# A change to a kernel

A Trainium2 kernel in raw Bass. Each change is traced through the code before it is run; then its result is given, and at the end why.

## The inputs

The reference program's inputs, by name, type and shape:

~~~text
x: float32 [128, 32, 512]
cond_512: float32 [128, 64]
L0_cond_weights: float32 [4, 32, 32, 3]
L0_cond_biases: float32 [4, 32]
L0_cond_mod_w: float32 [4, 32, 64]
L0_cond_mod_b: float32 [4, 32]
L0_ffn_W: float32 [512, 512]
L0_ffn_bias: float32 [512]
L0_ffn_A: float32 [16, 16, 512]
L0_ffn_Bf: float32 [16, 512, 16]
L0_ffn_coeffs: float32 [16]
L0_ffn_scales: float32 [16]
L1_cond_weights: float32 [4, 32, 32, 3]
L1_cond_biases: float32 [4, 32]
L1_cond_mod_w: float32 [4, 32, 64]
L1_cond_mod_b: float32 [4, 32]
L1_ffn_W_base: float32 [512, 512]
L1_ffn_b_base: float32 [512]
L1_ffn_W_router: float32 [8, 512]
L1_ffn_lora_A: float32 [8, 16, 512]
L1_ffn_lora_B: float32 [8, 512, 16]
L2_cond_weights: float32 [4, 32, 32, 3]
L2_cond_biases: float32 [4, 32]
L2_cond_mod_w: float32 [4, 32, 64]
L2_cond_mod_b: float32 [4, 32]
L2_ffn_gate: float32 [8, 16]
L2_ffn_kernel: float32 [512, 512]
L2_ffn_bias: float32 [512]
L2_ffn_lora_A: float32 [16, 32, 512]
L2_ffn_lora_B: float32 [16, 512, 32]
L2_ffn_lora_A_shared: float32 [32, 512]
L2_ffn_lora_B_shared: float32 [512, 32]
L3_cond_weights: float32 [4, 32, 32, 3]
L3_cond_biases: float32 [4, 32]
L3_cond_mod_w: float32 [4, 32, 64]
L3_cond_mod_b: float32 [4, 32]
L3_ffn_W_up: float32 [512, 512]
L3_ffn_gate_w: float32 [4, 512]
L3_ffn_expert_bias: float32 [4]
L3_ffn_lora_A: float32 [4, 8, 512]
L3_ffn_lora_B: float32 [4, 512, 8]
~~~

## The kernel

This version passes the check below. Parts that the changes do not touch are left out, as marked.

~~~python
from contextlib import ExitStack
import numpy as np
import concourse.bass as bass
from concourse import mybir
SAMPLES, CH, LEN = 128, 32, 512
LAYERS, CONVS, TAPS, STYLE = 4, 4, 3, 64
P = 128
ROWS = P // CH
GROUP = ROWS * ROWS
GROUPS = SAMPLES // GROUP
ITERS = GROUPS // 2
KB = LEN // P
HALO = LEN + 2
E1, R1 = 8, 16
R2 = 32
E3, R3 = 4, 8
SCALE = 1.0 / float(np.sqrt(CH * TAPS ** 2))
EPS = 1e-08
Z1 = E1 * R1 + 2 * E1
Z23 = 2 * R2
LORA1_SCALE = 2.0
LOWEST = -3.0e38
F32 = mybir.dt.float32
F32R = mybir.dt.float32r
PASSES = ((0, 0), (0, 1), (1, 0))
ALU = mybir.AluOpType
ACT = mybir.ActivationFunctionType
AX = mybir.AxisListType
T_A, T_A2, T_B, T_B2, T_S = 0, CONVS, CONVS + 1, CONVS + 2, CONVS + 4
T_E = T_S + 1
KINDS = T_E + 4
GF = 2 * ROWS
RAW, TAPS_V, GHOSTS = 2 * TAPS - 1, 2 * TAPS + 2, 2
PAIRS_V = ((3, 0), (1, 1), (5, -1))
PAD = 2
ON_ACT, ON_DVE = (0, 2), (1, 3)
DOWN = (
    ((0, 0),), ((0, 1), (1, 1), (2, 0)), ((1, 0), (2, 1)),
    ((0, 1), (1, 0)), ((0, 0), (1, 1), (2, 1)), ((2, 0),),
)
DOWN_FACTORS = (0.125, 0.375)
def product_tiles(pe, banks, keep, l):
    for s, at, first, count in (*((t, CH * t, 0, TAPS) for t in range(TAPS)),
                                (TAPS, RAW * CH, TAPS - 1, 1), (TAPS + 1, (RAW + 1) * CH, 0, 1)):
        for d in range(ROWS):
            for r in range(ROWS):
                rows, c = slice(CH * r, CH * (r + 1)), (r + d) % ROWS
                last = pe.matmul(banks[r][CH * c:CH * (c + 1), at:at + count * CH], keep["up"][rows, l, s],
                                 keep["w2s"][rows, (r + c) % ROWS, first * CH:(first + count) * CH],
                                 start=(s == 0), stop=True, skip_group_check=True)
    return last
def conv0_tiles(pe, banks, keep, l):
    for t in range(TAPS):
        for d in range(ROWS):
            for r in range(ROWS):
                rows, c = slice(CH * r, CH * (r + 1)), (r + d) % ROWS
                last = pe.matmul(banks[r][CH * c:CH * (c + 1)], keep["cw"][rows, 0, l, t],
                                 keep["xs"][rows, (r + c) % ROWS, t:t + LEN],
                                 start=(t == 0), stop=(t == TAPS - 1), skip_group_check=True)
    return last
def conv2_tiles(pe, banks, keep, u):
    steps = [(tap, 2, 0, PAD + shift, LEN, 0) for tap, shift in PAIRS_V]
    steps += [(TAPS_V, 1, 0, PAD, 1, 0), (TAPS_V + 1, 1, 1, PAD + LEN - 1, 1, LEN - 1)]
    steps += [(0, 1, 1, PAD + 2, LEN, 0), (TAPS_V - 1, 1, 0, PAD - 2, LEN, 0)]
    for i, (tap, count, parity, start, length, at) in enumerate(steps):
        for d in range(2):
            for r in range(ROWS):
# ... lines 68 to 73 left out
    return last
def down_tiles(pe, banks, keep, l, u):
    for t in range(TAPS):
        for d in range(ROWS):
            for h in range(2):
                rows, c = slice(2 * CH * h, 2 * CH * (h + 1)), (2 * h + d) % ROWS
                a = (2 * u + h - c) % ROWS
                last = pe.matmul(banks[2 * u + h][CH * a:CH * (a + 1)], keep["down"][rows, l, t],
                                 keep["y2"][u][rows, c, t:t + LEN],
                                 start=(t == 0), stop=(t == TAPS - 1), skip_group_check=True)
    return last
def setup_program(nc, ctx, io, keep, scratch):
    def sb(name, shape, dt=F32):
        return ctx.enter_context(nc.sbuf_tensor(name, shape, dt))
    def sem(name):
        return ctx.enter_context(nc.semaphore(name))
    LK = LAYERS * CONVS
    GR = GROUPS * ROWS
# ... lines 92 to 99 left out
    SIDES = (0, 1, 3, 2, 2)
# ... lines 101 to 106 left out
    BIASES = LAYERS * 3 * 2 * GR
# ... lines 108 to 112 left out
    DN = LAYERS * TAPS * CH
# ... lines 114 to 137 left out
    bank_a, bank_b = keep["bank_a"], keep["bank_b"]
# ... lines 139 to 148 left out
    mod_done, mod_ready, square_ready, var_done, var_ready, root_ready, chain, a_ready, table_ready = (
        sem(n) for n in ("mod_done", "mod_ready", "square_ready", "var_done", "var_ready",
                         "root_ready", "chain", "a_ready", "table_ready"))
# ... lines 152 to 171 left out
    def column(kind, r):
        return table[:, 0, 0, kind, r:r + 1]
    with nc.Block() as block:
        @block.sync
        def _(sp):
            for name, dst, src in (
                ("cond", cond[:], io["cond"]), ("cond_v", cond_v[:], io["cond_v"]), ("mod_w", mod_w[:], io["mod_w"]), ("mod_b", mod_b[:], io["mod_b"]),
                ("cw", cw[:], io["cw"]), ("conv_b", conv_b[:], io["conv_b"]),
            ):
                sp.dma_start(dst, src).then_inc(loaded[name], 16)
            for b in range(ROWS):
                sp.dma_start(keep["x_in"][:, b], io["x"][0][:, b]).then_inc(keep["x_loaded"][b], 16)
            for name, dst, src in (("coeffs", coeffs[:], io["coeffs"]), ("scales", scales[:], io["scales"]),
                                   ("b0", b0, io["b0"]), ("a0", a0, io["a0"])):
                sp.dma_start(dst, src).then_inc(loaded[name], 16)
            sp.wait_ge(square_ready, 1)
            sp.wait_ge(scale_ready, 1)
            for name, dst, src in (("a1", a1, io["a1"][:, :, 0:P]), ("b1", b1, io["b1"])):
                sp.dma_start(dst, src).then_inc(loaded[name], 16)
            sp.wait_ge(keep["c0_done"], 1)
            for name, dst, src in (("ob", keep["ob"][:], io["ob"]), ("w0", w0[:], io["w"][:, 0]), ("w2", w2[:], io["w"][:, 2]), ("b2", b2[:], io["b2"]), ("a2", a2[:], io["a2"])):
                sp.dma_start(dst, src).then_inc(loaded[name], 16)
            sp.wait_ge(keep["xb_ready"], ROWS)
            for b in range(ROWS):
                sp.dma_start(keep["x_in"][:, b], io["x"][1][:, b]).then_inc(keep["x_loaded"][b], 16)
            sp.wait_ge(w2_ready, KB)
            sp.dma_start(scratch["w2"], w2[:]).then_inc(w2_out, 16)
            for name, eff, i, done, out in (("b2", b2eff, 0, b2_hi, b2_out), ("b2", b2eff, 1, b2_lo, b2_out),
                                            ("a2", a2eff, 0, a2_hi, keep["a2_out"]),
                                            ("a2", a2eff, 1, a2_lo, keep["a2_out"])):
                sp.wait_ge(done, 2)
                for h in range(2):
                    sp.dma_start(scratch[name][i, 4 * h:4 * h + 4].rearrange("b r n -> (b r) n"),
                                 eff[i][:, h].bitcast(F32)).then_inc(out[2 * i + h], 16)
            for s in b2_out:
                sp.wait_ge(s, 16)
            sp.wait_ge(w2_out, 16)
        @block.scalar
        def _(act):
# ... lines 211 to 227 left out
            for dst, src in (
                (keep["ident"][:], io["ident"]), (keep["iota"][:], io["iota"]),
                (keep["eb3"][:], io["eb3"]), (keep["cb3"][:], io["cb3"]),
            ):
                act.dma_start(dst, src).then_inc(kept, 16)
                n += 1
            act.wait_ge(var_ready, 1)
            a.activation(root[:], var[:], ACT.Sqrt).then_inc(root_ready, 1)
            def products(n):
                act.wait_ge(keep["pr_done"], n + 1)
                if n:
                    act.wait_ge(keep["wv_ready"], n)
                for r in range(ROWS):
                    a.activation(raw_v[:, r, 1:RAW + 1].rearrange("p k o -> p (k o)"), bank_a[r][:, 0:RAW * CH],
                                 ACT.Copy).then_inc(keep["raw_ready"], 1)
                    a.activation(wv[:, r, TAPS_V:].rearrange("p k o -> p (k o)"),
                                 bank_a[r][:, RAW * CH:(RAW + GHOSTS) * CH], ACT.Copy).then_inc(keep["ghosts_ready"], 1)
            def evacuate_2(u):
                scale, bank = (T_A + 2, T_A2)[u], (bank_b, bank_a)[u]
                act.wait_ge(keep["c2_done"], u + 1)
                for r in ON_ACT:
                    a.activation(y2[u][:, r, 1:LEN + 1], bank[r][:], ACT.Identity, bias=column(T_B2 + u, r),
                                 scale=column(scale, r)).then_inc(keep["y2_act"], 1)
            products(0)
            act.wait_ge(keep["c0_done"], 1)
            act.wait_ge(a_ready, 1)
            for r in ON_ACT:
                a.activation(y0[:, r, PAD:PAD + LEN], bank_b[r][:], ACT.Identity, bias=column(T_B, r),
                             scale=column(T_A, r)).then_inc(keep["y0_act"], 1)
            act.wait_ge(bias_done, 1)
            for i in range(2):
                a.activation(bias_2[:, 2 * i:2 * i + 2].rearrange("p l k u f -> p (l k u f)"),
                             bank_a[i][:, 0:2 * 3 * 2 * GR], ACT.Copy).then_inc(bias_copied, 1)
            for p in range(KB):
                act.wait_ge(w0_done, p + 1)
                a.activation(w0_add[:, p], w0_ps[p][:], ACT.Copy).then_inc(w0_copied, 1)
            act.wait_ge(table_ready, 1)
            evacuate_2(0)
            evacuate_2(1)
            act.wait_ge(w0_ready, KB)
            for h in range(2):
                act.wait_ge(b2_done, h + 1)
                a.activation(b2eff[0][:, h], b2_ps[h][:], ACT.Copy).then_inc(b2_hi, 1)
            products(1)
            act.wait_ge(blocks, 2 * TAPS)
            for g in range(ROWS):
                rows = slice(CH * g, CH * (g + 1))
                ins = a.activation(keep["down"][rows], w_dn[rows, :, TAPS * (g % 2):TAPS * (g % 2 + 1)], ACT.Copy)
            ins.then_inc(down_ready, 1)
            for name, raw, hi, *_ in small:
                act.wait_ge(loaded[name], 16 * (len(PASSES) if name == "b3" else 1))
                a.activation(hi, raw, ACT.Copy).then_inc(small_hi, 1)
            for h in range(2):
                act.wait_ge(a2_done, h + 1)
                a.activation(a2eff[0][:, h], a2_ps[h][:], ACT.Copy).then_inc(a2_hi, 1)
            act.wait_ge(kept, 16 * n)
        @block.gpsimd
        def _(pool):
            g = nc.gpsimd
            def scaled_weights(n):
                if n:
                    pool.wait_ge(keep["pr_done"], n)
                g.tensor_tensor(w2s[:], cw[:, 2, 0].rearrange("p t o -> p (t o)").unsqueeze(1)
                                .broadcast_to((P, ROWS, TAPS * CH)),
                                table[:, 0, 0, T_A + 1, ROWS * n:ROWS * (n + 1)].unsqueeze(2)
                                .broadcast_to((P, ROWS, TAPS * CH)), ALU.mult).then_inc(keep["w2s_ready"], 1)
            def scaled_input(n):
                for b in range(ROWS):
                    pool.wait_ge(keep["x_loaded"][b], 16 * (n + 1))
                    g.tensor_tensor(xs[:, b, 1:LEN + 1], keep["x_in"][:, b],
                                    column(T_S, ROWS * n + b).broadcast_to((P, LEN)),
                                    ALU.mult).then_inc(keep["xs_ready"], 1)
            def blurred(n):
                pool.wait_ge(keep["raw_ready"], ROWS * (n + 1))
                for i, (src, dst, at) in enumerate(((raw_v, sum_v[0], 1), (sum_v[0], sum_v[1], 1), (sum_v[1], wv, 0))):
                    if i:
                        pool.wait_ge(keep["v_sums"], 2 * n + i)
                    count = RAW + 1 + i
                    ins = g.tensor_tensor(dst[:, :, at:at + count].rearrange("p r k o -> p r (k o)"),
                                          src[:, :, 0:count].rearrange("p r k o -> p r (k o)"),
                                          src[:, :, 1:count + 1].rearrange("p r k o -> p r (k o)"), ALU.add)
                    ins.then_inc(keep["v_sums"] if i < 2 else keep["wv_ready"], 1)
            pool.wait_ge(loaded["cw"], 16)
            pool.wait_ge(scale_ready, 1)
            scaled_weights(0)
            pool.wait_ge(pads_zero, 1)
            scaled_input(0)
            pool.wait_ge(loaded["coeffs"], 16)
            pool.wait_ge(loaded["scales"], 16)
            pool.wait_ge(loaded["b0"], 16)
            g.tensor_tensor(mix[:], coeffs[:], scales[:], ALU.mult).then_inc(mix_done, 1)
            pool.wait_ge(mix_done, 1)
            for kk in range(2):
                g.tensor_tensor(b0[:, kk], b0[:, kk], mix[:, kk:kk + 1].broadcast_to((P, LEN)),
                                ALU.mult).then_inc(b0_ready, 1)
            blurred(0)
            pool.wait_ge(loaded["gate"], 16)
            pool.wait_ge(loaded["delta"], 16)
            for kk in range(4):
                g.tensor_tensor(gmat[:, kk], gate_t[:, kk].unsqueeze(2).broadcast_to((P, 8, R2)),
                                delta[:].unsqueeze(1).broadcast_to((P, 8, R2)), ALU.mult).then_inc(gm_ready, 1)
            pool.wait_ge(loaded["ob"], 16)
            for b in range(ROWS):
                g.tensor_tensor(x[:, b], keep["x_in"][:, b], keep["ob"][:, 0], ALU.add).then_inc(keep["xb_ready"], 1)
            scaled_weights(1)
            pool.wait_ge(loaded["w0"], 16)
            for p in range(KB):
                pool.wait_ge(w0_copied, p + 1)
                g.tensor_tensor(w0[:, p], w0_add[:, p], w0[:, p], ALU.add).then_inc(w0_ready, 1)
            pool.wait_ge(keep["c0_done"], 1)
            scaled_input(1)
            blurred(1)
        @block.vector
        def _(dve):
            v = nc.vector
            steps = 0
            def then(ins):
                nonlocal steps
                steps += 1
                ins.then_inc(chain, 1)
                dve.wait_ge(chain, steps)
            def wide(small_, n):
                return small_.unsqueeze(2).broadcast_to((P, small_.shape[1], n))
# ... lines 351 to 373 left out
            def by_pair(t):
                return t.rearrange("p l (i c) -> p i l c", i=ITERS)
            def m(k, side):
                return by_pair(mod[:, :, k, side])
            def m_v(k, u, ls):
                return by_pair(mod_v[:, ls, k, u])
            def d(side, ls):
                return by_pair(demod[:, ls, side])
            def bias(k, ls):
                return conv_b[:, ls, k].unsqueeze(1).unsqueeze(3).broadcast_to((P, ITERS, ls.stop - ls.start, GF))
# ... lines 384 to 397 left out
            def biases_of(ls):
                for u in range(2):
                    ins = v.tensor_tensor(add[:, :, u, ls], m_v(1, u, ls), bias(2, ls), ALU.mult)
                for u, scale in ((0, T_A + 2), (1, T_A2)):
                    v.tensor_tensor(table[:, :, ls, T_B2 + u], table[:, :, ls, scale], by_pair(bias_2[:, ls, 0, u]), ALU.mult)
                    for end in range(2):
                        ins = v.tensor_tensor(table[:, :, ls, T_E + 2 * u + end], table[:, :, ls, scale],
                                              by_pair(bias_2[:, ls, 1 + end, u]), ALU.mult)
                then(ins)
                for u in range(2):
                    ins = v.tensor_tensor(table[:, :, ls, T_B2 + u], table[:, :, ls, T_B2 + u], add[:, :, u, ls], ALU.add)
                return ins
            S_SIDE = 0
# ... lines 411 to 440 left out
            dve.wait_ge(root_ready, 1)
            scales_of(LAYER_0).then_inc(a_ready, 1)
            dve.wait_ge(a_ready, 1)
            dve.wait_ge(keep["c0_done"], 1)
            for r in ON_DVE:
                v.tensor_scalar(y0[:, r, PAD:PAD + LEN], bank_b[r][:], column(T_A, r), column(T_B, r),
                                ALU.mult, ALU.add).then_inc(keep["y0_dve"], 1)
            def blocks_of(terms):
                out, (t0, f0), *rest = terms
                out = w_dn[:, :, out]
                if not rest:
                    v.tensor_copy(out, part_dn[:, :, t0, f0]).then_inc(blocks, 1)
                    return
                (t1, f1), *rest = rest
                ins = v.tensor_tensor(out, part_dn[:, :, t0, f0], part_dn[:, :, t1, f1], ALU.add)
                for t2, f2 in rest:
                    then(ins)
                    ins = v.tensor_tensor(out, out, part_dn[:, :, t2, f2], ALU.add)
                ins.then_inc(blocks, 1)
            dve.wait_ge(bias_copied, 2)
            biases_of(LAYER_0).then_inc(table_ready, 1)
            dve.wait_ge(table_ready, 1)
            for i, f in enumerate(DOWN_FACTORS):
                ins = v.tensor_scalar(part_dn[:, :, :, i], cw[:, 3], f, None, ALU.mult)
# ... lines 465 to 469 left out
            def evacuate_2(u):
                scale, bank = (T_A + 2, T_A2)[u], (bank_b, bank_a)[u]
                dve.wait_ge(keep["c2_done"], u + 1)
                for r in ON_DVE:
                    v.tensor_scalar(y2[u][:, r, 1:LEN + 1], bank[r][:], column(scale, r), column(T_B2 + u, r),
                                    ALU.mult, ALU.add).then_inc(keep["y2_dve"], 1)
                dve.wait_ge(keep["y2_dve"], 2 * u + 2)
                dve.wait_ge(keep["y2_act"], 2 * u + 2)
                ends = y2[u][:, :, 1:LEN + 1:LEN - 1]
                v.tensor_tensor(ends, ends, table[:, 0, 0, T_E + 2 * u:T_E + 2 * u + 2, 0:ROWS]
                                .rearrange("p e r -> p r e"), ALU.add).then_inc(keep["y2_ends"], 1)
            evacuate_2(0)
            for n in range(TAPS, 2 * TAPS):
# ... lines 483 to 502 left out
        def _(pe):
# ... lines 504 to 520 left out
                for i, k in enumerate(SIDES):
                    out = var_last_ps[:, l] if i == 4 else var_ps[:, l, i]
                    for r in range(ROWS):
                        rows = slice(CH * r, CH * (r + 1))
                        last = pe.matmul(out[rows], sq[rows, l, k, 0], mod_sq[rows, l, i], start=True, stop=True)
            last.then_inc(var_done, 1)
            pe.wait_ge(up_ready, 1)
            pe.wait_ge(keep["w2s_ready"], 1)
            pe.wait_ge(mod_ready, 3)
            product_tiles(pe, bank_a, keep, 0).then_inc(keep["pr_done"], 1)
            pe.wait_ge(keep["xs_ready"], ROWS)
            pe.wait_ge(pads_zero, 1)
            pe.wait_ge(var_ready, 1)
            conv0_tiles(pe, bank_b, keep, 0).then_inc(keep["c0_done"], 1)
            pe.wait_ge(bias_w_ready, 1)
            pe.wait_ge(bias_v_ready, 1)
            pe.wait_ge(keep["raw_ready"], ROWS)
            pe.wait_ge(keep["ghosts_ready"], ROWS)
            for l in range(LAYERS):
                for kind in range(3):
                    at = (l % 2 * 3 + kind) * 2 * GR
                    for r in range(ROWS):
                        rows = slice(CH * r, CH * (r + 1))
                        last = pe.matmul(bank_a[l // 2][rows, at:at + 2 * GR], bias_w[rows, l, r % 2, kind],
                                         bias_v[rows, l].rearrange("p u f -> p (u f)"), start=True, stop=True)
            last.then_inc(bias_done, 1)
# ... lines 547 to 558 left out
            pe.wait_ge(w0_copied, KB)
            conv2_tiles(pe, bank_a, keep, 1).then_inc(keep["c2_done"], 1)
            pe.wait_ge(loaded["as2"], 16)
            pe.wait_ge(loaded["bs2"], 16)
            pe.wait_ge(keep["y2_ends"], 1)
            for p in range(KB):
                pe.matmul(w2_ps[p][:], as2[:, p * P:(p + 1) * P], bs2[:], start=True, stop=True).then_inc(w2_done, 1)
            pe.wait_ge(gm_ready, 4)
            pe.wait_ge(loaded["a2"], 16)
            pe.wait_ge(loaded["b2"], 16)
            g2 = gmat[:].rearrange("p k b r -> p k (b r)")
            for banks, raw, done, added in ((b2_ps, b2, b2_done, 2), (a2_ps, a2, a2_done, KB)):
                pe.wait_ge(w2_ready, added)
                if done is a2_done:
                    pe.wait_ge(keep["w2s_ready"], 2)
                    pe.wait_ge(keep["y2_ends"], 2)
                    product_tiles(pe, bank_a, keep, 0).then_inc(keep["pr_done"], 1)
                for h in range(2):
                    for kk in range(4):
                        last = pe.matmul(banks[h][:], g2[:, kk, h * P:(h + 1) * P], raw[:, kk],
                                         start=(kk == 0), stop=(kk == 3))
                    last.then_inc(done, 1)
            pe.wait_ge(down_ready, 1)
            pe.wait_ge(keep["raw_ready"], 2 * ROWS)
            pe.wait_ge(keep["ghosts_ready"], 2 * ROWS)
            for u in range(2):
                down_tiles(pe, bank_a, keep, 0, u).then_inc(keep["dn_done"], 1)
def main_program(nc, ctx, io, keep, scratch):
    def sb(name, shape, dt=F32):
        return ctx.enter_context(nc.sbuf_tensor(name, shape, dt))
    def sem(name):
        return ctx.enter_context(nc.semaphore(name))
# ... lines 591 to 593 left out
    y2, y3 = keep["y2"], keep["y3"]
    y3t = [sb(f"y3t_{part}", [P, KB, GROUP * CH], F32R) for part in ("hi", "lo")]
    z_raw = sb("z_raw", [P, GROUP * CH])
    logits = sb("logits", [P, GROUP * CH])
# ... lines 598 to 606 left out
    bank_a, bank_b = keep["bank_a"], keep["bank_b"]
# ... lines 608 to 618 left out
    c0_done, pr_done, w2s_ready, v_sums, wv_ready, raw_ready, ghosts_ready, y0_act, y0_dve = (
        keep[n] for n in ("c0_done", "pr_done", "w2s_ready", "v_sums", "wv_ready", "raw_ready", "ghosts_ready",
                          "y0_act", "y0_dve"))
    y2_act, y2_dve, y2_ends = (keep[n] for n in ("y2_act", "y2_dve", "y2_ends"))
# ... lines 623 to 628 left out
    STEP = 2 * LAYERS
    PHASES = ITERS * STEP
    EFF = (1, 4)
    def layer(n):
        return n % STEP // 2
    def group(n):
        return 2 * (n // STEP) + n % 2
    def tiles(n, t):
        return ROWS * n + t
    def evacuated(n, t=2):
        return 2 * n + t
    USES = 5
    def use(n):
        return USES * (n // STEP) + (0, 1, 2 + n % 2, 4)[layer(n)]
    MADE = [u for u in range(USES * ITERS) if u < USES or u % USES in (2, 3)]
    MADE_IN = {(0, 1, STEP - 5, STEP - 3, STEP - 2)[u % USES] + STEP * (u // USES): u for u in MADE}
    def made(u, t):
        return KB * MADE.index(u) + t
    def loads(u):
        return sum(1 for v in range(USES, u + 1) if v % 2 == u % 2 and v not in MADE)
    def before(n, layers):
        return sum(1 for i in range(n) if layer(i) in layers)
    def biased(n, t):
        return ROWS * before(n, (0, 1, 2)) + t
    def column(n, kind, r):
        at = ROWS * (n % 2) + r
        return keep["tab"][:, n // STEP, layer(n), kind, at:at + 1]
    def columns(n, kind):
        at = ROWS * (n % 2)
        return keep["tab"][:, n // STEP, layer(n), kind, at:at + ROWS]
    with nc.Block() as block:
        @block.sync
        def _(sp):
            def load_x(G):
                for b in range(ROWS):
                    sp.dma_start(x_in[:, b], io["x"][G][:, b]).then_inc(x_loaded[b], 16)
            def load_adapters(it):
                for g in range(2):
                    for j, (i_a, i_b) in enumerate(PASSES):
                        rows = slice(R2 * j, R2 * (j + 1))
                        sp.dma_start(keep["a2s"][rows, g].bitcast(F32),
                                     scratch["a2"][i_a][2 * it + g]).then_inc(adapters_loaded, 16)
                        sp.dma_start(keep["b2s"][rows, g].bitcast(F32),
                                     scratch["b2"][i_b][2 * it + g]).then_inc(adapters_loaded, 16)
            def load_raw(l):
                src = scratch["w2"] if l == 2 else io["w"][:, l]
                sp.dma_start(w_raw[:], src).then_inc(w_raw_loaded, 16)
            def keep_weights(u, l):
                sp.wait_ge(w_lo, made(u, KB))
                for i in range(2):
                    sp.dma_start(scratch["w"][i, l], w[u % 2][i][:].bitcast(F32)).then_inc(w_kept, 16)
            def load_weights(u, l):
                for i in range(2):
                    sp.dma_start(w[u % 2][i][:].bitcast(F32), scratch["w"][i, l]).then_inc(w_loaded[u % 2], 16)
# ... lines 683 to 687 left out
            for n in range(1, PHASES + 1):
# ... lines 689 to 718 left out
                m = n - 1
                if m >= 0 and layer(m) == LAYERS - 1:
                    for b in range(ROWS):
                        sp.wait_ge(x_ready, tiles(m, b + 1))
                        sp.dma_start(io["out"][group(m)][:, b], out_tiles[b % 2][:]).then_inc(stored[b % 2], 16)
            for u in range(2):
                sp.wait_ge(stored[u], 16 * GROUPS * 2)
        @block.gpsimd
        def _(pool):
            g_ = nc.gpsimd
            def scaled_weights(n):
                pool.wait_ge(pr_done, n)
                g_.tensor_tensor(w2s[:], keep["cw"][:, 2, layer(n)].rearrange("p t o -> p (t o)").unsqueeze(1)
                                 .broadcast_to((P, ROWS, TAPS * CH)),
                                 columns(n, T_A + 1).unsqueeze(2).broadcast_to((P, ROWS, TAPS * CH)),
                                 ALU.mult).then_inc(w2s_ready, 1)
            def blurred(n):
                pool.wait_ge(raw_ready, tiles(n, ROWS))
                chain_ = ((raw_v, sum_v[0], 1), (sum_v[0], sum_v[1], 1), (sum_v[1], wv, 0))
                for i, (src, dst, at) in enumerate(chain_):
                    if i:
                        pool.wait_ge(v_sums, 2 * n + i)
                    count = RAW + 1 + i
                    ins = g_.tensor_tensor(dst[:, :, at:at + count].rearrange("p r k o -> p r (k o)"),
                                           src[:, :, 0:count].rearrange("p r k o -> p r (k o)"),
                                           src[:, :, 1:count + 1].rearrange("p r k o -> p r (k o)"), ALU.add)
                    ins.then_inc(v_sums if i < 2 else wv_ready, 1)
            for n in range(1, PHASES):
                l, g = layer(n), n % 2
                src = x[g] if l else x_in
                for b in range(ROWS if n > 1 else 0):
                    if l:
                        pool.wait_ge(x_ready, tiles(n - 2, b + 1))
                    else:
                        pool.wait_ge(x_loaded[b], 16 * (group(n) + 1))
                    pool.wait_ge(c0_done, n)
                    nc.gpsimd.tensor_tensor(xs[:, b, 1:LEN + 1], src[:, b], column(n, T_S, b).broadcast_to((P, LEN)),
                                            ALU.mult).then_inc(xs_ready, 1)
                if n - 1 in MADE_IN:
                    u = MADE_IN[n - 1]
                    raw = w_sum if u % USES in (2, 3) else w_raw
                    for k in range(KB):
                        pool.wait_ge(w_hi, made(u, k + 1))
                        nc.gpsimd.tensor_tensor(w[u % 2][1][:, k], raw[:, k], w[u % 2][0][:, k].bitcast(F32),
                                                ALU.subtract).then_inc(w_lo, 1)
                if l < LAYERS - 1:
                    for b in range(ROWS):
                        if l == 0 and n >= 2:
                            pool.wait_ge(x_ready, tiles(n - 2, b + 1))
                        nc.gpsimd.tensor_tensor(x[g][:, b], src[:, b], keep["ob"][:, l], ALU.add).then_inc(xb_ready, 1)
                if n + 1 < PHASES:
                    scaled_weights(n + 1)
                    blurred(n + 1)
        @block.scalar
        def _(act):
            a = nc.scalar
            def evacuate_0(n):
                act.wait_ge(c0_done, n + 1)
                for r in ON_ACT:
                    a.activation(y0[:, r, PAD:PAD + LEN], bank_b[r][:], ACT.Identity, bias=column(n, T_B, r), scale=column(n, T_A, r)).then_inc(y0_act, 1)
            def evacuate_2(n, u):
                scale, bank = (T_A + 2, T_A2)[u], (bank_b, bank_a)[u]
                act.wait_ge(c2_done, 2 * n + u + 1)
                for r in ON_ACT:
                    a.activation(y2[u][:, r, 1:LEN + 1], bank[r][:], ACT.Identity, bias=column(n, T_B2 + u, r), scale=column(n, scale, r)).then_inc(y2_act, 1)
            def evacuate_3(n):
                for u in range(2):
                    act.wait_ge(dn_done, 2 * n + u + 1)
                    r = ON_ACT[u]
                    a.activation(y3[:, r], bank_a[r][:], ACT.Identity, bias=keep["cb3"][:, layer(n):layer(n) + 1], scale=column(n, T_A + 3, r)).then_inc(y3_act, 1)
            def products(n):
                act.wait_ge(pr_done, n + 1)
                act.wait_ge(wv_ready, n)
                for r in range(ROWS):
                    a.activation(raw_v[:, r, 1:RAW + 1].rearrange("p k o -> p (k o)"), bank_a[r][:, 0:RAW * CH],
                                 ACT.Copy).then_inc(raw_ready, 1)
                    a.activation(wv[:, r, TAPS_V:].rearrange("p k o -> p (k o)"),
                                 bank_a[r][:, RAW * CH:(RAW + GHOSTS) * CH], ACT.Copy).then_inc(ghosts_ready, 1)
            def turned(m):
                for k in range(KB):
                    act.wait_ge(tr_done, tiles(m, k + 1))
                    a.activation(y3t[0][:, k], bank_a[k][:], ACT.Copy).then_inc(y3t_hi, 1)
            def adapter(m):
                l = layer(m)
                if l in (1, 3):
                    act.wait_ge(z_done, before(m, (1, 3)) + 1)
                if l == 1:
                    a.activation(z_raw[:], z_ps[:], ACT.Copy)
                    a.activation(logits[0:2 * E1], logit_ps[0:2 * E1], ACT.Copy).then_inc(z_raw_ready, 1)
                elif l == 3:
                    a.activation(z_raw[:], z_ps[:], ACT.Copy).then_inc(z_raw_ready, 1)
            def exponentials(m):
                if layer(m) == 1:
                    act.wait_ge(exp_in, before(m, (1,)) + 1)
                    a.activation(ex[:], r_a[:], ACT.Exp).then_inc(exp_done, 1)
            def adapter_turned(m):
                if layer(m) in (1, 3):
                    rows = E1 * R1 if layer(m) == 1 else len(PASSES) * E3 * R3
                    act.wait_ge(zt_done, before(m, (1, 3)) + 1)
                    a.activation(zt[0][0:rows], zt_ps[0:rows], ACT.Copy).then_inc(zt_hi, 1)
            def weights_hi(u):
                raw = w_raw
                if u % USES in (2, 3):
                    raw = w_sum
                    act.wait_ge(w_sum_ready, KB * (2 * (u // USES) + u % USES - 1))
                    act.wait_ge(lin_done, tiles(STEP * (u // USES) + 2 * (u % USES - 1), 0))
                    if u < USES:
                        act.wait_ge(w_kept, 32 * (u - 1))
                else:
                    if u:
                        act.wait_ge(w_raw_loaded, 16 * (u - (u == 4)))
                    if u == 4:
                        act.wait_ge(lin_done, tiles(STEP - 3, 0))
                for k in range(KB):
                    a.activation(w[u % 2][0][:, k], raw[:, k], ACT.Copy).then_inc(w_hi, 1)
            evacuate_3(0)
            weights_hi(0)
            for n in range(1, PHASES + 1):
                m, convolve = n - 1, n < PHASES
                if convolve:
                    evacuate_0(n)
                turned(m)
                if convolve:
                    evacuate_2(n, 0)
                    evacuate_2(n, 1)
                adapter(m)
                exponentials(m)
                if n + 1 < PHASES:
                    products(n + 1)
                adapter_turned(m)
                if n in MADE_IN:
                    weights_hi(MADE_IN[n])
                if convolve:
                    evacuate_3(n)
        @block.vector
        def _(dve):
            v = nc.vector
            steps = 0
            def then(ins):
                nonlocal steps
                steps += 1
                ins.then_inc(rchain, 1)
                dve.wait_ge(rchain, steps)
            def evacuate_0(n):
                dve.wait_ge(c0_done, n + 1)
                for r in ON_DVE:
                    v.tensor_scalar(y0[:, r, PAD:PAD + LEN], bank_b[r][:], column(n, T_A, r), column(n, T_B, r),
                                    ALU.mult, ALU.add).then_inc(y0_dve, 1)
            def evacuate_2(n, u):
                scale, bank = (T_A + 2, T_A2)[u], (bank_b, bank_a)[u]
                dve.wait_ge(c2_done, 2 * n + u + 1)
                for r in ON_DVE:
                    v.tensor_scalar(y2[u][:, r, 1:LEN + 1], bank[r][:], column(n, scale, r), column(n, T_B2 + u, r),
                                    ALU.mult, ALU.add).then_inc(y2_dve, 1)
                dve.wait_ge(y2_dve, tiles(n, 2 * u + 2))
                dve.wait_ge(y2_act, tiles(n, 2 * u + 2))
                ends = y2[u][:, :, 1:LEN + 1:LEN - 1]
                at = ROWS * (n % 2)
                v.tensor_tensor(ends, ends, keep["tab"][:, n // STEP, layer(n), T_E + 2 * u:T_E + 2 * u + 2, at:at + ROWS]
                                .rearrange("p e r -> p r e"), ALU.add).then_inc(y2_ends, 1)
            def evacuate_3(n):
                for u in range(2):
                    dve.wait_ge(dn_done, 2 * n + u + 1)
                    r = ON_DVE[u]
                    v.tensor_scalar(y3[:, r], bank_a[r][:], column(n, T_A + 3, r), keep["cb3"][:, layer(n):layer(n) + 1],
                                    ALU.mult, ALU.add).then_inc(y3_dve, 1)
            def turned(m):
                for k in range(KB):
                    dve.wait_ge(y3t_hi, tiles(m, k + 1))
                    v.tensor_tensor(y3t[1][:, k], bank_a[k][:], y3t[0][:, k].bitcast(F32),
                                    ALU.subtract).then_inc(y3t_ready, 1)
            def residual(m, b):
                l, g = layer(m), m % 2
                dve.wait_ge(lin_done, tiles(m, b + 1))
                if l < LAYERS - 1:
                    dve.wait_ge(xb_ready, biased(m, b + 1))
                    result = x[g][:, b]
                else:
                    result = out_tiles[b % 2][:]
                    if group(m) or b >= 2:
                        dve.wait_ge(stored[b % 2], 16 * (2 * group(m) + b // 2))
                v.tensor_tensor(result, lin_ps[b][:], x[g][:, b], ALU.add).then_inc(x_ready, 1)
            def wide(small, e):
                return small[:].unsqueeze(2).broadcast_to((P, ROWS, e))
            def best(scores, e, mask, top):
                iota = keep["iota"][:, 0:e].unsqueeze(1).broadcast_to((P, ROWS, e))
                then(v.tensor_reduce(top[:], scores, AX.X, ALU.max))
                then(v.tensor_tensor(r_b[:, :, 0:e], scores, wide(top, e), ALU.is_equal))
                then(v.tensor_tensor(r_b[:, :, 0:e], r_b[:, :, 0:e], iota, ALU.mult))
                then(v.tensor_reduce(ix[:], r_b[:, :, 0:e], AX.X, ALU.min))
                then(v.tensor_tensor(mask[:, :, 0:e], wide(ix, e), iota, ALU.is_equal))
# ... lines 910 to 947 left out
            def effective(m, half):
                if m % STEP not in EFF:
                    return
                e = 2 * (m // STEP) + EFF.index(m % STEP)
                dve.wait_ge(w_raw_loaded, 16 * (2 if m < STEP else 4))
                if e:
                    u = USES * ((e - 1) // 2) + 2 + (e - 1) % 2
                    dve.wait_ge(w_lo, made(u, KB))
                for k in (2 * half, 2 * half + 1):
                    dve.wait_ge(eff_done, KB * e + k + 1)
                    v.tensor_tensor(w_sum[:, k], bank_b[k][:], w_raw[:, k], ALU.add).then_inc(w_sum_ready, 1)
            def adapter_turned(m):
                l = layer(m)
                if l in (1, 3):
                    rows = slice(0, E1 * R1) if l == 1 else slice(2 * E3 * R3, 3 * E3 * R3)
                    dve.wait_ge(zt_hi, before(m, (1, 3)) + 1)
                    v.tensor_tensor(zt[1 if l == 1 else 0][rows], zt_ps[rows], zt[0][rows].bitcast(F32),
                                    ALU.subtract).then_inc(zt_ready, 1)
# ... lines 966 to 990 left out
        @block.tensor
        def _(pe):
            def conv0(n):
                if n >= 2:
                    pe.wait_ge(x_ready, tiles(n - 2, ROWS))
                    if (n - 2) % STEP in EFF:
                        pe.wait_ge(w_sum_ready, summed(n - 2) + KB)
                pe.wait_ge(xs_ready, tiles(n, ROWS))
                conv0_tiles(pe, bank_b, keep, layer(n)).then_inc(c0_done, 1)
            def products(n):
                pe.wait_ge(w2s_ready, n + 1)
                pe.wait_ge(y2_ends, 2 * n)
                product_tiles(pe, bank_a, keep, layer(n)).then_inc(pr_done, 1)
            def conv2(n, u):
                if u == 0:
                    pe.wait_ge(y0_act, evacuated(n))
                    pe.wait_ge(y0_dve, evacuated(n))
                    pe.wait_ge(wv_ready, n + 1)
                    pe.wait_ge(ghosts_ready, tiles(n, ROWS))
                elif n:
                    pe.wait_ge(y3t_ready, tiles(n - 1, KB))
                conv2_tiles(pe, (bank_b, bank_a)[u], keep, u).then_inc(c2_done, 1)
            def down(n, u):
                pe.wait_ge(y2_ends, 2 * n + 2)
                if n + 1 < PHASES:
                    pe.wait_ge(raw_ready, tiles(n + 1, ROWS))
                    pe.wait_ge(ghosts_ready, tiles(n + 1, ROWS))
                down_tiles(pe, bank_a, keep, layer(n), u).then_inc(dn_done, 1)
            def turn(m):
                pe.wait_ge(y3_act, evacuated(m))
                pe.wait_ge(y3_dve, evacuated(m))
                for k in range(KB):
                    for b in range(ROWS):
                        ins = pe.transpose(bank_a[k][:, P * b:P * (b + 1)], y3[:, b, P * k:P * (k + 1)], ident[:])
                    ins.then_inc(tr_done, 1)
            def adapter(m, convolve):
# ... lines 1027 to 1030 left out
                if convolve:
                    pe.wait_ge(y2_ends, 2 * (m + 1) + 1)
                else:
                    pe.wait_ge(x_ready, tiles(m - 1, ROWS))
# ... lines 1035 to 1045 left out
            def effective(m, half):
                if m % STEP not in EFF:
                    return
                g = EFF.index(m % STEP)
                pe.wait_ge(adapters_loaded, 192 * (m // STEP + 1))
                if half:
                    pe.wait_ge(x_ready, tiles(m, 2))
                for k in (2 * half, 2 * half + 1):
                    pe.matmul(bank_b[k][:], keep["a2s"][:, g, P * k:P * (k + 1)], keep["b2s"][:, g],
                              start=True, stop=True).then_inc(eff_done, 1)
            def to_tokens(m):
                l = layer(m)
                if l not in (1, 3):
                    return
                pe.wait_ge(z_raw_ready, before(m, (1, 3)) + 1)
                for t in range(ROWS):
                    tokens = slice(P * t, P * (t + 1))
                    ins = pe.transpose(z_ps[:, tokens], z_raw[:, tokens], ident[:])
                    if l == 1:
                        ins = pe.transpose(logit_ps[:, tokens], logits[:, tokens], ident[:])
                ins.then_inc(z_turned, 1)
            def adapter_turn(m):
                l = layer(m)
                if l not in (1, 3):
                    return
                rows = E1 * R1 if l == 1 else len(PASSES) * E3 * R3
                pe.wait_ge(z_ready, before(m, (1, 3)) + 1)
                for t in range(ROWS):
                    ins = pe.transpose(zt_ps[0:rows, P * t:P * (t + 1)], z[:, t, 0:rows], ident[:])
                ins.then_inc(zt_done, 1)
            def base(m, b):
                l = layer(m)
                for k in range(KB):
                    for i, (yi, wi) in enumerate(PASSES):
                        ins = pe.matmul(lin_ps[b][:], y3t[yi][:, k, P * b:P * (b + 1)], w[use(m) % 2][wi][:, k],
                                        start=(k == 0 and i == 0), stop=(k == KB - 1 and i == 2 and l in (0, 2)))
                if l in (0, 2):
                    ins.then_inc(lin_done, 1)
            def adapted(m, b):
                l = layer(m)
                if l not in (1, 3):
                    return
                tokens = slice(P * b, P * (b + 1))
                if l == 1:
                    for i, (zi, bi) in enumerate(PASSES):
                        ins = pe.matmul(lin_ps[b][:], zt[zi][:, tokens], keep["b1"][bi][:], start=False, stop=(i == 2))
                else:
                    ins = pe.matmul(lin_ps[b][:], zt[0][0:len(PASSES) * E3 * R3, tokens], keep["b3s"][:],
                                    start=False, stop=True)
                ins.then_inc(lin_done, 1)
            def weights(m, convolve):
                if convolve:
                    pe.wait_ge(y2_ends, 2 * (m + 1) + 1)
                u = use(m)
                if u in MADE:
                    pe.wait_ge(w_lo, made(u, KB))
                else:
                    pe.wait_ge(w_loaded[u % 2], 32 * loads(u))
            def linear_back(m):
                adapter_turn(m)
                base(m, 2)
                pe.wait_ge(zt_ready, before(m, (1, 3)) + 1)
                for b in range(3):
                    adapted(m, b)
                base(m, 3)
                adapted(m, 3)
            def summed(m):
                return KB * (2 * (m // STEP) + EFF.index(m % STEP))
            for n in range(1, PHASES + 1):
                m, convolve = n - 1, n < PHASES
                adapts = layer(m) in (1, 3)
                if convolve:
                    conv0(n)
# ... lines 1119 to 1121 left out
                    conv2(n, 1)
                if adapts:
                    adapter(m, convolve)
                pe.wait_ge(y3t_ready, tiles(m, KB))
                weights(m, convolve)
                base(m, 0)
                effective(m, 0)
                if adapts:
                    to_tokens(m)
                    base(m, 1)
                if n + 1 < PHASES:
                    products(n + 1)
                if adapts:
                    linear_back(m)
                else:
                    base(m, 1)
                    if m % STEP in EFF:
                        pe.wait_ge(w_sum_ready, summed(m) + 2)
                    base(m, 2)
                    base(m, 3)
                    effective(m, 1)
                if convolve:
                    down(n, 0)
                    down(n, 1)
def build(nc, io):
    with ExitStack() as ctx:
        def sb(name, shape, dt=F32):
            return ctx.enter_context(nc.sbuf_tensor(name, shape, dt))
        def pair(name, shape):
            return [sb(f"{name}_{part}", shape, F32R) for part in ("hi", "lo")]
        def ksem(name):
            return ctx.enter_context(nc.semaphore(name))
        keep = {
            **{n: ksem(n) for n in ("xs_ready", "c0_done", "pr_done", "w2s_ready", "v_sums", "wv_ready", "raw_ready",
                                    "ghosts_ready", "y0_act", "y0_dve", "c2_done", "dn_done", "xb_ready",
                                    "y2_act", "y2_dve", "y2_ends")},
            "a2_out": [ksem(f"a2_out{i}") for i in range(4)],
            "bank_a": [ctx.enter_context(nc.psum_tensor(f"bank_a{r}", [P, LEN], F32)) for r in range(ROWS)],
            "bank_b": [ctx.enter_context(nc.psum_tensor(f"bank_b{r}", [P, LEN], F32)) for r in range(ROWS)],
# ... lines 1161 to 1172 left out
            "x_loaded": [ctx.enter_context(nc.semaphore(f"x_loaded{b}")) for b in range(ROWS)],
# ... lines 1174 to 1190 left out
        scratch = {
            "w": nc.dram_tensor("w_scratch", [2, LAYERS, P, KB, LEN], F32).ap(),
            "w2": nc.dram_tensor("w2_scratch", [P, KB, LEN], F32).ap(),
            "a2": nc.dram_tensor("a2_scratch", [2, 8, R2, LEN], F32).ap(),
            "b2": nc.dram_tensor("b2_scratch", [2, 8, R2, LEN], F32).ap(),
# ... lines 1196 to 1200 left out
def host_layout(i):
    c = np.ascontiguousarray
    def rows(a):
        return c(a.reshape((KB, P) + a.shape[1:]).swapaxes(0, 1))
    def rep(a):
        return c(np.tile(a, (ROWS,) + (1,) * (a.ndim - 1)))
    def every(a):
        return c(np.tile(a[None], (P,) + (1,) * a.ndim))
# ... lines 1209 to 1215 left out
    at = np.arange(ROWS)
# ... lines 1217 to 1228 left out
    return {k: c(a) for k, a in {
# ... lines 1230 to 1242 left out
        "iota": np.tile(np.arange(8, dtype=np.float32) - 8.0, (P, 1)),
# ... lines 1244 to 1248 left out
        "delta": np.tile(np.eye(R2, dtype=np.float32), (ROWS, 1)),
# ... lines 1250 to 1256 left out
def kernel(**inputs):
    import concourse.bacc as bacc
    from concourse.bass_utils import run_bass_kernel_spmd
    arrays = host_layout({k: np.asarray(v) for k, v in inputs.items()})
    nc = bacc.Bacc("TRN2", target_bir_lowering=False, num_devices=1)
    io = {k: nc.dram_tensor(f"in_{k}", a.shape, mybir.dt.from_np(a.dtype), kind="ExternalInput").ap()
          for k, a in arrays.items()}
    io["out"] = nc.dram_tensor("out_x", arrays["x"].shape, F32, kind="ExternalOutput").ap()
    build(nc, io)
    r = run_bass_kernel_spmd(nc, [{f"in_{k}": a for k, a in arrays.items()}], core_ids=[0])
    y = r.results[0]["out_x"].reshape(GROUPS, ROWS, CH, ROWS, LEN)
    return np.ascontiguousarray(y.transpose(0, 1, 3, 2, 4)).reshape(SAMPLES, CH, LEN)
~~~

## The check

Each version is built for the chip and then run in the instruction-level simulator with its race detector on. The run must end, and the outputs must be finite and agree with the reference within bounds. A version can fail by a data race, a semaphore race, a deadlock, NaN or inf, wrong values, a read of memory that it has not written, or a refusal by the build. The simulator fills memory that was never written with NaN and refuses most reads of bytes that still belong to an earlier tile. The race detector takes semaphore waits and drains, with what follows from them, as order. Queue order serves between TensorE's matmuls and transposes, except in the row-tile case below; on another engine it does not order a compute instruction's write after an earlier compute instruction's read, whatever the distance. It also counts as data races, when nothing orders them, two engines on one PSUM bank and 32-partition quadrant, reads included; two matmuls from different row tiles of one tiling mode into one bank and quadrant; and two Pool instructions in which different Q7 cores both read or both write the same 16 partitions, the cores being counted from each operand's start partition. A wait on an engine's compute instruction covers its earlier compute instructions. Most reads of SBUF or PSUM bytes last written under another tensor's name are refused, padding included.

## Change 1, to the kernel above

~~~diff
--- before.py
+++ after.py
@@ -39,9 +39,10 @@
     ((0, 1), (1, 0)), ((0, 0), (1, 1), (2, 1)), ((2, 0),),
 )
 DOWN_FACTORS = (0.125, 0.375)
-def product_tiles(pe, banks, keep, l):
-    for s, at, first, count in (*((t, CH * t, 0, TAPS) for t in range(TAPS)),
-                                (TAPS, RAW * CH, TAPS - 1, 1), (TAPS + 1, (RAW + 1) * CH, 0, 1)):
+def product_tiles(pe, banks, keep, l, ghosts):
+    parts = (tuple((t, CH * t, 0, TAPS) for t in range(TAPS)),
+             ((TAPS, RAW * CH, TAPS - 1, 1), (TAPS + 1, (RAW + 1) * CH, 0, 1)))
+    for s, at, first, count in parts[ghosts]:
         for d in range(ROWS):
             for r in range(ROWS):
                 rows, c = slice(CH * r, CH * (r + 1)), (r + d) % ROWS
@@ -234,7 +235,7 @@
             act.wait_ge(var_ready, 1)
             a.activation(root[:], var[:], ACT.Sqrt).then_inc(root_ready, 1)
             def products(n):
-                act.wait_ge(keep["pr_done"], n + 1)
+                act.wait_ge(keep["pr_done"], 2 * n + 2)
                 if n:
                     act.wait_ge(keep["wv_ready"], n)
                 for r in range(ROWS):
@@ -286,7 +287,7 @@
             g = nc.gpsimd
             def scaled_weights(n):
                 if n:
-                    pool.wait_ge(keep["pr_done"], n)
+                    pool.wait_ge(keep["pr_done"], 2 * n)
                 g.tensor_tensor(w2s[:], cw[:, 2, 0].rearrange("p t o -> p (t o)").unsqueeze(1)
                                 .broadcast_to((P, ROWS, TAPS * CH)),
                                 table[:, 0, 0, T_A + 1, ROWS * n:ROWS * (n + 1)].unsqueeze(2)
@@ -320,7 +321,9 @@
             for kk in range(2):
                 g.tensor_tensor(b0[:, kk], b0[:, kk], mix[:, kk:kk + 1].broadcast_to((P, LEN)),
                                 ALU.mult).then_inc(b0_ready, 1)
+            pool.wait_ge(a_ready, 1)
             blurred(0)
+            pool.wait_ge(table_ready, 1)
             pool.wait_ge(loaded["gate"], 16)
             pool.wait_ge(loaded["delta"], 16)
             for kk in range(4):
@@ -527,7 +530,8 @@
             pe.wait_ge(up_ready, 1)
             pe.wait_ge(keep["w2s_ready"], 1)
             pe.wait_ge(mod_ready, 3)
-            product_tiles(pe, bank_a, keep, 0).then_inc(keep["pr_done"], 1)
+            for part in range(2):
+                product_tiles(pe, bank_a, keep, 0, part).then_inc(keep["pr_done"], 1)
             pe.wait_ge(keep["xs_ready"], ROWS)
             pe.wait_ge(pads_zero, 1)
             pe.wait_ge(var_ready, 1)
@@ -572,7 +576,8 @@
                 if done is a2_done:
                     pe.wait_ge(keep["w2s_ready"], 2)
                     pe.wait_ge(keep["y2_ends"], 2)
-                    product_tiles(pe, bank_a, keep, 0).then_inc(keep["pr_done"], 1)
+                    for part in range(2):
+                        product_tiles(pe, bank_a, keep, 0, part).then_inc(keep["pr_done"], 1)
                 for h in range(2):
                     for kk in range(4):
                         last = pe.matmul(banks[h][:], g2[:, kk, h * P:(h + 1) * P], raw[:, kk],
@@ -727,7 +732,7 @@
         def _(pool):
             g_ = nc.gpsimd
             def scaled_weights(n):
-                pool.wait_ge(pr_done, n)
+                pool.wait_ge(pr_done, 2 * n)
                 g_.tensor_tensor(w2s[:], keep["cw"][:, 2, layer(n)].rearrange("p t o -> p (t o)").unsqueeze(1)
                                  .broadcast_to((P, ROWS, TAPS * CH)),
                                  columns(n, T_A + 1).unsqueeze(2).broadcast_to((P, ROWS, TAPS * CH)),
@@ -787,11 +792,14 @@
                     r = ON_ACT[u]
                     a.activation(y3[:, r], bank_a[r][:], ACT.Identity, bias=keep["cb3"][:, layer(n):layer(n) + 1], scale=column(n, T_A + 3, r)).then_inc(y3_act, 1)
             def products(n):
-                act.wait_ge(pr_done, n + 1)
+                act.wait_ge(pr_done, 2 * n + 1)
                 act.wait_ge(wv_ready, n)
                 for r in range(ROWS):
                     a.activation(raw_v[:, r, 1:RAW + 1].rearrange("p k o -> p (k o)"), bank_a[r][:, 0:RAW * CH],
                                  ACT.Copy).then_inc(raw_ready, 1)
+            def ghosts(n):
+                act.wait_ge(pr_done, 2 * n + 2)
+                for r in range(ROWS):
                     a.activation(wv[:, r, TAPS_V:].rearrange("p k o -> p (k o)"),
                                  bank_a[r][:, RAW * CH:(RAW + GHOSTS) * CH], ACT.Copy).then_inc(ghosts_ready, 1)
             def turned(m):
@@ -845,6 +853,7 @@
                 exponentials(m)
                 if n + 1 < PHASES:
                     products(n + 1)
+                    ghosts(n + 1)
                 adapter_turned(m)
                 if n in MADE_IN:
                     weights_hi(MADE_IN[n])
@@ -997,10 +1006,13 @@
                         pe.wait_ge(w_sum_ready, summed(n - 2) + KB)
                 pe.wait_ge(xs_ready, tiles(n, ROWS))
                 conv0_tiles(pe, bank_b, keep, layer(n)).then_inc(c0_done, 1)
-            def products(n):
-                pe.wait_ge(w2s_ready, n + 1)
-                pe.wait_ge(y2_ends, 2 * n)
-                product_tiles(pe, bank_a, keep, layer(n)).then_inc(pr_done, 1)
+            def products(n, part):
+                if n >= PHASES:
+                    return
+                if part == 0:
+                    pe.wait_ge(w2s_ready, n + 1)
+                    pe.wait_ge(y2_ends, 2 * n)
+                product_tiles(pe, bank_a, keep, layer(n), part).then_inc(pr_done, 1)
             def conv2(n, u):
                 if u == 0:
                     pe.wait_ge(y0_act, evacuated(n))
@@ -1128,13 +1140,12 @@
                 effective(m, 0)
                 if adapts:
                     to_tokens(m)
-                    base(m, 1)
-                if n + 1 < PHASES:
-                    products(n + 1)
+                products(n + 1, 0)
+                base(m, 1)
+                products(n + 1, 1)
                 if adapts:
                     linear_back(m)
                 else:
-                    base(m, 1)
                     if m % STEP in EFF:
                         pe.wait_ge(w_sum_ready, summed(m) + 2)
                     base(m, 2)
~~~

### Trace

1. The hunks, in order.
- `product_tiles`: gains `ghosts`. Part 0 is s = 0, 1, 2 and part 1 is s = 3, 4. It writes `banks[r]` and reads `up` and `w2s`.
- Setup ACT `products`: the `pr_done` wait goes from n+1 to 2n+2.
- Setup Pool `scaled_weights`: the `pr_done` wait goes from n to 2n.
- Setup Pool: new waits, `a_ready` >= 1 before `blurred(0)` and `table_ready` >= 1 after it.
- Setup PE, two places: two calls, each incrementing `pr_done`.
- Main Pool `scaled_weights`: the `pr_done` wait becomes 2n.
- Main ACT: `products` waits for 2n+1 and copies to `raw_v`. The new `ghosts` waits for 2n+2 and copies to `wv[:, r, TAPS_V:]`.
- Main ACT loop: `ghosts(n + 1)` follows `products(n + 1)`.
- Main PE `products(n, part)`: the waits apply to part 0 only, and it returns early at n >= PHASES.
- Main PE loop: `products(n + 1, 0)`, `base(m, 1)`, `products(n + 1, 1)`.

2. Columns and accumulation. CH = 32, TAPS = 3, RAW = 5. Part 0 writes columns 0:96, 32:128 and 64:160. Part 1 writes 160:192 and 192:224. For each bank r, c = (r+d) % 4 covers all four quadrants in both parts. Does the split break the written-bits? `start=(s == 0)` is true only in part 0. The Trainium skill, page "PSUM — Partial Sum Buffer", states that a starting matmul clears the bits of the whole bank on the quadrants it writes, and that a later non-starting matmul overwrites where the bit is clear. Part 1 therefore overwrites columns 160:224, provided nothing else writes `bank_a` between the parts. Only `base(m, 1)` lies between them, and it writes `lin_ps[1]`. The definition of `lin_ps` is left out and is not guessed at. Bank r is always written from row tile r, so no cross-row-tile pair is added inside `product_tiles`.

3. The `pr_done` count. Setup makes 2 increments for phase 0 and 2 for phase 1, ending at 4. The main loop has PHASES = ITERS·STEP = 4·8 = 32. Trip n = 1 runs phase 2 and brings the count to 5, then 6. Trip n = 15 runs phase 16, giving 33 and 34. Trip n = 30 runs phase 31, giving 63 and 64. Trips 31 and 32 return early. After part 0 of phase k the count is 2k+1, and after part 1 it is 2k+2. Every increment comes from the PE in order, so each wait value names one matmul.

4. Setup ACT. `products(0)` waits for 2 and `products(1)` waits for 4, which means both parts are complete before any read of `bank_a`. The setup reads are as safe as before.

5. `w2s` reuse. `scaled_weights(n)` overwrites `w2s`, which both parts of phase n−1 read. The end of phase n−1 is count 2(n−1)+2 = 2n, and the wait is `pool.wait_ge(pr_done, 2 * n)`. For n = 2 it needs 4, which setup supplies. For n = 31 it needs 62, reached in trip 29. The write follows both readers.

6. The new Pool waits in setup: can they close a cycle? `a_ready` comes from `scales_of(LAYER_0)` on DVE after `root_ready`, which follows `var_ready`. No printed line makes that chain depend on `blurred(0)`. `table_ready` needs `bias_copied` >= 2, which needs `bias_done`. That needs `raw_ready` and `ghosts_ready` >= 4 from ACT `products(0)`, plus `c0_done`, which needs `xs_ready`. Pool supplies `xs_ready` in `scaled_input(0)`, before the new waits. The Pool work now held back (`gm_ready`, `xb_ready`, the second `w2s_ready`, `w0_ready`) is waited on by printed lines that come after the bias matmuls. DVE lines 411 to 440 are left out. On the printed lines no cycle forms.

7. Main ACT `products` against PE part 1. Take trip n = 1, phase 2.
- PE issues part 0, and its last matmul raises `pr_done` to 5.
- ACT passes `act.wait_ge(pr_done, 2 * n + 1)` at 5 and `act.wait_ge(wv_ready, n)` at 2, the latter supplied by setup `blurred(1)`.
- ACT then reads `bank_a[r][:, 0:RAW * CH]`, columns 0:160 on all 128 partitions, for r = 0 to 3.
- PE runs `base(m, 1)`, which is 12 matmuls with no wait, and then `products(2, 1)`. With part = 1 the block under `if part == 0:` is skipped, so no wait is issued.
- Part 1 writes `banks[r][CH * c:CH * (c + 1), 160:192]` and `192:224` for every r and c.

Does any wait order the ACT reads before those writes? The PE's only printed wait on `raw_ready` in the main program is in `down`, `pe.wait_ge(raw_ready, tiles(n + 1, ROWS))`, which is issued after part 1. `base` holds no wait. Every PE wait before part 0 was passed before the ACT reads could start, because those reads need the increment from part 0. Do the writes come before the reads instead? The ACT wait is 5, and part 1 gives 6. Neither direction is ordered.

8. Do the disjoint columns save it? The columns are 0:160 and 160:224, but each `bank_a[r]` is [128, 512] fp32, 2 KiB per partition, which is one bank. The Trainium skill, page "PSUM — Partial Sum Buffer", states that two engines on one bank and quadrant collide even at different addresses, and that guards must go by bank and quadrant. The check counts such a pair as a data race. The ACT read spans all four quadrants and the PE writes all four. In the passing version the single wait `pr_done` >= n+1 came after all five steps, so this pair is new. It is a data race in trip n = 1 and in every trip up to n = 30.

9. Remaining places. `ghosts(n)` waits for 2n+2 before reading columns 160:224, which is ordered after part 1. Its write to `wv[:, r, 8:]` follows the `pr_done` wait, and PE `conv2(n, 1)`, the earlier reader of `wv`, precedes `products(n + 1, 0)` in the same trip. The `raw_ready` and `ghosts_ready` counts stay at 4 per phase, matching `tiles(n + 1, ROWS)` in `down`. Part 0 now comes before `base(m, 1)`. It waits for `w2s_ready` >= n+2 from Pool trip n, whose `x_ready` waits reach phase n−2 = m−1 at most, so there is no cycle through `lin_done` of phase m. No operand or space changes.

10. Weighing. Setup closes on steps 4 to 6 as far as it is printed. The counts agree, and no printed deadlock exists. The fault of steps 7 and 8 rests on a missing wait, so it holds on every schedule for a detector that takes only semaphore waits and drains as order between two engines. The forecast is a PSUM bank conflict between the ACT copy of `bank_a[r][:, 0:160]` and the ghost matmuls into `bank_a[r]`, first met in phase 2.

Verdict before the run: it fails with a data race (chance of passing: 4 in 100).

### Result

The version failed with a data race.

~~~text
PsumBankConflict: PSUM bank conflict (core 0): Activation READ(bank_a0) and the earlier PE WRITE(bank_a0) both use PSUM bank 0, partitions 0-31, and nothing orders them: the earlier instruction is PE instruction #869 and engine Activation is only synchronized with PE instructions through #856.
Prior Instruction I-5388 :  PE Matmult out=[dt.float32@bank_a0_set+160:[[512, 32], [1, 32]]] in=[dt.float32@w2s_set+64:[[384, 32], [1, 32]], dt.float32@w_up_set+256:[[640, 32], [1, 32]]] start_tensor_calc=False stop_tensor_calc=True tile_size=(32, 32) tile_position=(0, 0) 
Current Instruction I-2134 : ACT Activation wait:S[wv_ready]>=2 out=[dt.float32@raw_v_set+32:[[896, 128], [1, 160]]] in=[dt.float32@bank_a0_set:[[512, 128], [1, 160]], 0, 1, 0] func=ActivationFunctionType.Copy  update:S[raw_ready]++1
~~~

## Trying a fix

Steps 7 and 8 found this. The Activation is the main ACT copy into `raw_v` of columns 0:160. PE #869, writing `bank_a0` from column 160, is a part 1 matmul of phase 2, beyond the synchronized #856. Part 1 must wait for those copies.

~~~diff
--- before.py
+++ after.py
@@ -1013,4 +1013,6 @@
                     pe.wait_ge(w2s_ready, n + 1)
                     pe.wait_ge(y2_ends, 2 * n)
+                else:
+                    pe.wait_ge(raw_ready, tiles(n, ROWS))
                 product_tiles(pe, bank_a, keep, layer(n), part).then_inc(pr_done, 1)
             def conv2(n, u):
~~~

For phase 2 part 1 waits for `raw_ready` 12, which counts all four copies, so the bank reads precede the ghost writes; `ghosts` still follows `pr_done` 6. The new risk is a cycle: ACT reaches the copies after `exponentials(m)`, whose `exp_in` comes from partly hidden DVE code. Its last input from the PE is likely `z_turned` from `to_tokens`, issued before part 0, and `wv_ready` was already needed by `conv2`. No cycle appears, so a pass is likely. Chance of passing: 90 in 100.

The patched version passed the check.

The pass confirms that ordering the `raw_v` copies before part 1 closes the race; the patched version was not run on a chip. It cures the fault and keeps the split and the early copy, but gives up the overlap of that copy with the ghost matmuls. "Part 1 must wait" is too strong: the ACT copies could wait for `2 * n + 2` instead. The forecast's `exp_in` order rested on left-out lines.

## Why change 1 failed

The deciding rule comes from the check and from the Trainium skill, page "PSUM — Partial Sum Buffer": two engines on one bank and 32-partition quadrant need an order, even at disjoint columns. In the original kernel the ACT wait `n + 1` followed all five steps, which protected the same copy.

A chip could be harmed too: the page reports `PSUM_COLLISION`, status 1004 and mostly wrong reads when such accesses overlap in time; whether they overlap here is not run.

The trace in hindsight. Steps 7 and 8 decided it, and they hold. The counts of steps 3 and 5 recount correctly.

Step 6 is false in one place: the held-back Pool work is "waited on by printed lines that come after the bias matmuls". `sp.wait_ge(keep["xb_ready"], ROWS)` stands on SP, where nothing before it waits for `bias_done`.

Steps 2 (`lin_ps`), 6 (DVE and PE lines) and 9 (`conv2_tiles` as reader of `wv`) rested on left-out lines. The patched version keeps the split, `base(m, 1)` between the parts and both Pool waits, so its pass closes those doubts in the simulator. The failing run stopped at its first race, in phase 2, so the races claimed for the later trips were not shown one by one.

To carry over. When a matmul group is split so that part of its PSUM output can be read early, check whether the remaining matmuls write the same bank and quadrant. If they do, and the reader is on another engine, either the reader must be ordered after the last of them, or they must be ordered after the reader, by a wait or by what follows from one, even when the columns are disjoint.
